# Staging of the last weight chunks, and the place and scratch buffer of the per-group mixing product, in the fused attention and FFN kernel

A Trainium2 kernel in raw Bass, reviewed for correctness before it was run.

## The reference

~~~python
import numpy as np
import jax
import jax.numpy as jnp
def _softmax(x, axis=-1):
    return jax.nn.softmax(x, axis=axis)
def _gelu(x):
    return jax.nn.gelu(x, approximate=True)
def _silu(x):
    return jax.nn.silu(x)
def _sigmoid(x):
    return jax.nn.sigmoid(x)
def _layernorm(x, axis=-1, eps=1e-05):
    m = jnp.mean(x, axis=axis, keepdims=True)
    v = jnp.var(x, axis=axis, keepdims=True)
    return (x - m) / jnp.sqrt(v + eps)
def _scatter_add(tgt, idx, src, axis=0):
    return tgt.at[idx].add(src)
def _segment_sum(src, seg, n):
    return jax.ops.segment_sum(src, seg, n)
kernel_name = 'mk_adaln_attn_ffn_d1_seqx_r8_fb44ea'
def setup_inputs(seed: int=0):
    np.random.seed(seed)
    _w = jnp.asarray
    def _rec_inputs():
        import jax
        import jax.numpy as jnp
        _rk = jax.random.key(seed)
        x = -0.000125 + 0.9999 * jax.random.normal(jax.random.fold_in(_rk, 1), (64, 32, 512), jnp.float32)
        _lenS = 32 - jax.random.randint(jax.random.fold_in(_rk, 7), (64,), 0, max(1, 32 // 4) + 1, jnp.int32)
        _lenS2 = 32 - jax.random.randint(jax.random.fold_in(_rk, 8), (64,), 0, max(1, 32 // 4) + 1, jnp.int32)
        cond_128 = 0.0061147 + 1.02565 * jax.random.normal(jax.random.fold_in(_rk, 11), (64, 128), jnp.float32)
        fside_S_0 = -0.022604 + 0.987366 * jax.random.normal(jax.random.fold_in(_rk, 12), (32,), jnp.float32)
        return (x, cond_128, fside_S_0)
    x, cond_128, fside_S_0 = _rec_inputs()
    def _L0_cond_setup():
        import jax, jax.numpy as jnp
        import numpy as np
        K = 8
        T = 1.0
        D_EMBD = 128
        IN_C = 32
        OUT_C = 32
        BS = 32
        H = 512
        HID = 128
        key = jax.random.key(seed)
        ks = jax.random.split(key, 10)
        s = lambda fan_in: 1.0 / np.sqrt(fan_in)
        return {'x': jax.random.normal(ks[0], (BS, IN_C, H), dtype=jnp.float32), 'embedding': jax.random.normal(ks[1], (BS, D_EMBD), dtype=jnp.float32), 'W0': jax.random.normal(ks[2], (D_EMBD, HID), dtype=jnp.float32) * s(D_EMBD), 'b0': jnp.zeros((HID,), dtype=jnp.float32), 'W1': jax.random.normal(ks[3], (HID, HID), dtype=jnp.float32) * s(HID), 'b1': jnp.zeros((HID,), dtype=jnp.float32), 'W2': jax.random.normal(ks[4], (HID, K), dtype=jnp.float32) * s(HID), 'b2': jnp.zeros((K,), dtype=jnp.float32), 'weight': jax.random.normal(ks[5], (K, OUT_C, IN_C, 1), dtype=jnp.float32) * s(IN_C), 'bias_k': jax.random.normal(ks[6], (K, OUT_C), dtype=jnp.float32) * 0.1}
    _L0_cond_all = _L0_cond_setup()
    _L0_cond_in = {k: v for k, v in _L0_cond_all.items() if k in ('W0', 'b0', 'W1', 'b1', 'W2', 'b2', 'weight', 'bias_k')}
    del _L0_cond_all
    def _L0_attn_setup():
        import jax, jax.numpy as jnp
        import numpy as np
        HIDDEN = 512
        NUM_HEADS = 32
        HEAD_DIM = HIDDEN // NUM_HEADS
        B, S = (2, 128)
        def _alibi_slopes(n):
            start = 2.0 ** (-2.0 ** (-(np.log2(n) - 3)))
            return np.array([start ** (i + 1) for i in range(n)], dtype=np.float32)
        key = jax.random.key(seed)
        k1, k2, k3, k4 = jax.random.split(key, 4)
        hidden_states = jax.random.normal(k1, (B, S, HIDDEN), jnp.float32)
        Wq = jax.random.normal(k2, (HIDDEN, HIDDEN), jnp.float32) * 0.02
        Wkv = jax.random.normal(k3, (HIDDEN, 2 * HEAD_DIM), jnp.float32) * 0.02
        Wo = jax.random.normal(k4, (HIDDEN, HIDDEN), jnp.float32) * 0.02
        return {'hidden_states': hidden_states, 'Wq': Wq, 'Wkv': Wkv, 'Wo': Wo}
    _L0_attn_all = _L0_attn_setup()
    _L0_attn_in = {k: v for k, v in _L0_attn_all.items() if k in ('Wq', 'Wkv', 'Wo')}
    del _L0_attn_all
    def _L0_cond2_setup():
        import jax, jax.numpy as jnp
        import numpy as np
        from jax import lax
        N, C_IN, L = (32, 32, 512)
        C_OUT, K, GROUPS = (32, 9, 4)
        C_DIM, PAD, STRIDE = (128, 4, 1)
        key = jax.random.key(seed)
        k1, k2, k3, k4, k5 = jax.random.split(key, 5)
        x = jax.random.normal(k1, (N, C_IN, L), dtype=jnp.float32)
        c = jax.random.normal(k2, (N, C_DIM), dtype=jnp.float32)
        weight = jax.random.normal(k3, (C_OUT, C_IN // GROUPS, K), dtype=jnp.float32)
        c_weight = jax.random.normal(k4, (C_OUT, C_DIM), dtype=jnp.float32)
        bias = jax.random.normal(k5, (C_OUT,), dtype=jnp.float32)
        return {'x': x, 'c': c, 'weight': weight, 'c_weight': c_weight, 'bias': bias}
    _L0_cond2_all = _L0_cond2_setup()
    _L0_cond2_in = {k: v for k, v in _L0_cond2_all.items() if k in ('weight', 'c_weight')}
    del _L0_cond2_all
    def _L0_ffn_setup():
        import jax, jax.numpy as jnp
        import numpy as np
        import math
        B, S, IN, OUT = (4, 256, 512, 512)
        E, R, K = (8, 64, 128)
        SCALE = 64.0 / 64.0
        MULTIPLIER = 1.0
        key = jax.random.key(seed)
        ks = jax.random.split(key, 6)
        return {'x': jax.random.normal(ks[0], (B, S, IN), jnp.float32), 'W_org': jax.random.normal(ks[1], (OUT, IN), jnp.float32) * 0.02, 'lora_down': jax.random.normal(ks[2], (E, IN, R), jnp.float32) * 0.02, 'lora_up': jax.random.normal(ks[3], (E, R, OUT), jnp.float32) * 0.02, 'lora_keys': jax.random.normal(ks[4], (E, K), jnp.float32), 'Wq': jax.random.normal(ks[5], (K, IN), jnp.float32) * 0.02}
    _L0_ffn_all = _L0_ffn_setup()
    _L0_ffn_in = {k: v for k, v in _L0_ffn_all.items() if k in ('W_org', 'lora_down', 'lora_up', 'lora_keys', 'Wq')}
    del _L0_ffn_all
    return {'x': x, 'cond_128': cond_128, 'fside_S_0': fside_S_0, 'L0_cond_W0': _L0_cond_in['W0'], 'L0_cond_b0': _L0_cond_in['b0'], 'L0_cond_W1': _L0_cond_in['W1'], 'L0_cond_b1': _L0_cond_in['b1'], 'L0_cond_W2': _L0_cond_in['W2'], 'L0_cond_b2': _L0_cond_in['b2'], 'L0_cond_weight': _L0_cond_in['weight'], 'L0_cond_bias_k': _L0_cond_in['bias_k'], 'L0_attn_Wq': _L0_attn_in['Wq'], 'L0_attn_Wkv': _L0_attn_in['Wkv'], 'L0_attn_Wo': _L0_attn_in['Wo'], 'L0_cond2_weight': _L0_cond2_in['weight'], 'L0_cond2_c_weight': _L0_cond2_in['c_weight'], 'L0_ffn_W_org': _L0_ffn_in['W_org'], 'L0_ffn_lora_down': _L0_ffn_in['lora_down'], 'L0_ffn_lora_up': _L0_ffn_in['lora_up'], 'L0_ffn_lora_keys': _L0_ffn_in['lora_keys'], 'L0_ffn_Wq': _L0_ffn_in['Wq']}
def reference(x, cond_128, fside_S_0, L0_cond_W0, L0_cond_b0, L0_cond_W1, L0_cond_b1, L0_cond_W2, L0_cond_b2, L0_cond_weight, L0_cond_bias_k, L0_attn_Wq, L0_attn_Wkv, L0_attn_Wo, L0_cond2_weight, L0_cond2_c_weight, L0_ffn_W_org, L0_ffn_lora_down, L0_ffn_lora_up, L0_ffn_lora_keys, L0_ffn_Wq):
    import jax
    import jax.numpy as jnp
    def _L0_cond_ref(x, embedding, W0, b0, W1, b1, W2, b2, weight, bias_k):
        import jax, jax.numpy as jnp
        import numpy as np
        K = 8
        T = 1.0
        D_EMBD = 128
        IN_C = 32
        OUT_C = 32
        BS = 32
        H = 512
        HID = 128
        h = jax.nn.gelu(embedding @ W0 + b0, approximate=False)
        h = jax.nn.gelu(h @ W1 + b1, approximate=False)
        att = jax.nn.softmax((h @ W2 + b2) / T, axis=-1)
        agg_w = jnp.einsum('bk,koi->boi', att, weight[..., 0])
        agg_b = att @ bias_k
        out = jnp.einsum('boi,bih->boh', agg_w, x) + agg_b[:, :, None]
        return out
    def _L0_attn_ref(hidden_states, Wq, Wkv, Wo):
        import jax, jax.numpy as jnp
        import numpy as np
        HIDDEN = 512
        NUM_HEADS = 32
        HEAD_DIM = HIDDEN // NUM_HEADS
        B, S = (2, 128)
        def _alibi_slopes(n):
            start = 2.0 ** (-2.0 ** (-(np.log2(n) - 3)))
            return np.array([start ** (i + 1) for i in range(n)], dtype=np.float32)
        b, s, h = hidden_states.shape
        scale = HEAD_DIM ** (-0.5)
        q = (hidden_states @ Wq).reshape(b, s, NUM_HEADS, HEAD_DIM)
        kv = hidden_states @ Wkv
        k, v = (kv[..., :HEAD_DIM], kv[..., HEAD_DIM:])
        scores = jnp.einsum('bqhd,bkd->bhqk', q, k) * scale
        pos = jnp.arange(s)
        slopes = jnp.asarray(_alibi_slopes(NUM_HEADS))
        bias = slopes[:, None, None] * (pos[None, None, :] - pos[None, :, None]).astype(jnp.float32)
        causal = pos[None, :] <= pos[:, None]
        scores = jnp.where(causal[None, None], scores + bias[None], -jnp.inf)
        attn = jax.nn.softmax(scores, axis=-1)
        out = jnp.einsum('bhqk,bkd->bqhd', attn, v).reshape(b, s, h)
        return out @ Wo
    def _L0_cond2_ref(x, c, weight, c_weight, bias):
        import jax, jax.numpy as jnp
        import numpy as np
        from jax import lax
        N, C_IN, L = (32, 32, 512)
        C_OUT, K, GROUPS = (32, 9, 4)
        C_DIM, PAD, STRIDE = (128, 4, 1)
        out = lax.conv_general_dilated(x, weight, window_strides=(STRIDE,), padding=[(PAD, PAD)], dimension_numbers=('NCH', 'OIH', 'NCH'), feature_group_count=GROUPS)
        ctx = jnp.einsum('nd,od->no', c, c_weight)
        out = out + ctx[:, :, None] + bias[None, :, None]
        return out
    def _L0_ffn_ref(x, W_org, lora_down, lora_up, lora_keys, Wq):
        import jax, jax.numpy as jnp
        import numpy as np
        import math
        B, S, IN, OUT = (4, 256, 512, 512)
        E, R, K = (8, 64, 128)
        SCALE = 64.0 / 64.0
        MULTIPLIER = 1.0
        base = jnp.einsum('bsi,oi->bso', x, W_org)
        q = jnp.einsum('bi,ki->bk', x.mean(axis=1), Wq)
        scores = jnp.einsum('bk,ek->be', q, lora_keys) / math.sqrt(K)
        coeffs = jax.nn.softmax(scores, axis=-1)
        h = jnp.einsum('bsi,eir->bser', x, lora_down)
        delta = jnp.einsum('be,bser,ero->bso', coeffs, h, lora_up)
        return base + delta * (SCALE * MULTIPLIER)
    x = x + _L0_attn_ref(_L0_cond_ref(x, cond_128, L0_cond_W0, L0_cond_b0, L0_cond_W1, L0_cond_b1, L0_cond_W2, L0_cond_b2, L0_cond_weight, L0_cond_bias_k), L0_attn_Wq, L0_attn_Wkv, L0_attn_Wo)
    x = x + _L0_ffn_ref(_L0_cond2_ref(x, cond_128, L0_cond2_weight, L0_cond2_c_weight, fside_S_0), L0_ffn_W_org, L0_ffn_lora_down, L0_ffn_lora_up, L0_ffn_lora_keys, L0_ffn_Wq)
    return x
_drawn_inputs = setup_inputs
def setup_inputs(seed=0):
    import zlib
    import numpy as np
    out = dict(_drawn_inputs(seed))
    spreads = {'L0_cond_b0': (0.0, 0.8), 'L0_cond_b1': (0.0, 2.0), 'L0_cond_b2': (0.0, 2.0)}
    factors = {'L0_cond_W0': 8.0,
     'L0_cond_W1': 8.0,
     'L0_cond_W2': 8.0,
     'L0_cond_weight': 2.714,
     'L0_cond_bias_k': 8.0,
     'L0_attn_Wq': 8.0,
     'L0_attn_Wkv': 2.918,
     'L0_attn_Wo': 2.903,
     'fside_S_0': 3.199}
    for name, (base, spread) in spreads.items():
        noise = np.random.default_rng([zlib.crc32(name.encode()), seed]).standard_normal(out[name].shape)
        drawn = base * np.exp(spread * noise) if base else spread * noise
        out[name] = jnp.asarray(drawn.astype(out[name].dtype))
    for name, factor in factors.items():
        out[name] = (out[name] * factor).astype(out[name].dtype)
    return out
~~~

## The kernel before

This version passed the check below.

Parts that the change does not touch are left out, as marked.

~~~python
import concourse.bass as bass
from concourse import mybir
from contextlib import ExitStack
F32 = mybir.dt.float32
F32R = mybir.dt.float32r
ALU = mybir.AluOpType
ACT = mybir.ActivationFunctionType
AX = mybir.AxisListType
P = 128
BATCH, SEQ, DIM = 64, 32, 512
TOK = BATCH * SEQ
GROUPS = 8
GT = TOK // GROUPS
GB = GT // SEQ
NQ = GT // P
PH = DIM // P
HEADS, HD = 32, 16
HC = P // HD
PAIRS = GB // 2
EXPERTS, RANK = 8, 64
MIX = 8
HI, LO = 0, 1
START = dict(sel=128, qmask=16, condT=64, w0=128, w1=128, w2=8, b0=1, b1=1, b2=8, bank_bias=128, bank_w=256, kdiag=8,
             cwT=128, fside=1)
KEEP = dict(alibi=256, kvscale=1, quad=4, lane=4, even=1, odd=1, keysT=8, wq2=512, ones=128, ident=128)
# ... lines 26 to 31 left out
START_AT, START_N = columns(START)
KEEP_AT, KEEP_N = columns(KEEP)
WEIGHTS = ["wq", "wo", "wd", "worg", "wu"]
def build(nc, x_d, start_d, keep_d, kvc_d, w_d, swap_d, out_d):
    ctx = ExitStack()
    with ctx:
        def sb(name, shape, dt=F32):
            return ctx.enter_context(nc.sbuf_tensor(name, shape, dt))
        def sem(name):
            return ctx.enter_context(nc.semaphore(name))
        W = {n: sb(n, [P, 2, PH, DIM], F32R) for n in WEIGHTS}
# ... lines 43 to 74 left out
        diag_att = aggb[:, DIM:DIM + BATCH // 4 * MIX]
        start = soft[:, 3:5, :].rearrange("p a b -> p (a b)")
        def st(name):
            a, b = START_AT[name]
            return start[:, a:b]
        def kp(name):
            a, b = KEEP_AT[name]
            return keep[:, a:b]
        def q_half(s, k):
            return q_x[:, s, :].rearrange("p (b c s) -> p b c s", b=GB, c=PH)[:, :, 2 * k:2 * k + 2, :]
        def av_part(half, q):
            return avbank[q][0:64].rearrange("p a (b h s) -> p (a b) h s", b=2, h=HC)[:, :, 4 * half:4 * half + 4]
        def o_part(s, half, q):
            return o_h[64 * half:64 * half + 64, s, :, q * P:(q + 1) * P].rearrange("p h (s b) -> p b h s", b=4)
        def yt_view(q):
            return ytbank[q].rearrange("p (b t o) -> p b t o", b=4, t=PH)
        def y_part(s, q):
            return c1_y[:, s, :, q * P:(q + 1) * P].rearrange("p t (o b) -> p b t o", b=4)
        ones = kp("ones")
        kvt = tmp[:, 0, 0:GT]
        kv_hl = soft[:, 3, :].bitcast(F32R).rearrange("p (s n) -> p s n", s=2)
        vnat = tmp[:, 1, :]
        kv_in = tmp[:, 0, 0:128].rearrange("p (t n) -> p t n", t=PH)
        def pb(name, banks=1):
            return ctx.enter_context(nc.psum_tensor(name, [P, banks, DIM], F32))
        feat, score, aux = pb("feat", 2), pb("score", 2), pb("aux", 2)
        rows = [pb(f"rows{q}") for q in range(NQ)]
        feat, sc = [feat[:, k, :] for k in range(2)], [score[:, k, :] for k in range(2)]
        row = [r[:, 0, :] for r in rows]
        small = aux[:, 1, :]
        ybank = [aux[:, 0, :], feat[0]]
        ytbank = [feat[1], aux[:, 0, :]]
        avbank = [score, aux]
        start_in, keep_in, kvc_in = sem("start_in"), sem("keep_in"), sem("kvc_in")
        stage_in = [sem(f"stage_in{u}") for u in range(5)]
        x_in, x1_in = sem("x_in"), [sem(f"x1_in{q}") for q in range(NQ)]
        k_spread = sem("k_spread")
        xph_in = [sem(f"xph_in{q}") for q in range(NQ)]
        out_done = [sem(f"out_done{q}") for q in range(NQ)]
        zeroed = sem("zeroed")
        w_hi, w_lo, kvc_hi, kvc_lo = sem("w_hi"), sem("w_lo"), sem("kvc_hi"), sem("kvc_lo")
        mlp_mm, mlp_act, mixs_dve, mixs_exp, bank_kept = (sem("mlp_mm"), sem("mlp_act"), sem("mixs_dve"),
                                                          sem("mixs_exp"), sem("bank_kept"))
        ctx_mm, ctx_done = sem("ctx_mm"), sem("ctx_done")
        agg_outer, agg_mm, agg_done = sem("agg_outer"), sem("agg_mm"), sem("agg_done")
        mix_prod, mix_red, mix_split, mix_ready = (sem("mix_prod"), sem("mix_red"), sem("mix_split"),
                                                   sem("mix_ready"))
        x_hi, x_lo = sem("x_hi"), sem("x_lo")
        c1_mm, c1_t, c1_hi, c1_lo = sem("c1_mm"), sem("c1_t"), sem("c1_hi"), sem("c1_lo")
        kv_mm, kv_t, kv_hi, kv_lo, v_tr, v_ready = (sem("kv_mm"), sem("kv_t"), sem("kv_hi"), sem("kv_lo"),
                                                    sem("v_tr"), sem("v_ready"))
        q_mm, q_hi, q_lo = sem("q_mm"), sem("q_hi"), sem("q_lo")
        s_mm, s_bias, s_max, s_sub, s_exp, s_sum, s_rec, s_norm, s_tr, p_hi, p_lo01, p_lo23 = (
            sem("s_mm"), sem("s_bias"), sem("s_max"), sem("s_sub"), sem("s_exp"), sem("s_sum"),
            sem("s_rec"), sem("s_norm"), sem("s_tr"), sem("p_hi"), sem("p_lo01"), sem("p_lo23"))
        av_mm, o_hi, o_lo = sem("av_mm"), sem("o_hi"), sem("o_lo")
        wo_mm, x1_add = sem("wo_mm"), sem("x1_add")
        xph_hi, xph_lo = sem("xph_hi"), sem("xph_lo")
        y_mm, y_t, yt_mm, y_sum, y_hi, y_lo = sem("y_mm"), sem("y_t"), sem("yt_mm"), sem("y_sum"), sem("y_hi"), sem("y_lo")
        co_mm, co_dve, co_exp = sem("co_mm"), sem("co_dve"), sem("co_exp")
        h_mm, h_t, h_hi, h_lo = sem("h_mm"), sem("h_t"), sem("h_hi"), sem("h_lo")
        out_mm, out_add = sem("out_mm"), sem("out_add")
        swap_out = [sem(f"swap_out{q}") for q in range(NQ)]
        swap_rows = [swap_d[q].rearrange("t i m j -> (i m) t j") for q in range(NQ)]
        swap_cols = [swap_d[q].rearrange("t i m j -> (t i) (m j)") for q in range(NQ)]
        x_g = x_d.rearrange("(g q p) c -> p g q c", q=NQ, p=P)
        out_g = out_d.rearrange("(g q p) c -> p g q c", q=NQ, p=P)
        NW = len(WEIGHTS) * PH
        X1_FREE = 3 * PH + 3
        SLOT = [n % 5 if n < X1_FREE else (n - X1_FREE) % 3 for n in range(NW)]
        def stage(n):
            return staging[:, SLOT[n], :] if SLOT[n] < 3 else x1[:, SLOT[n] - 3, :]
        def uses(n):
            before = [m for m in range(n) if SLOT[m] == SLOT[n]]
            return len(before) + 1, (before[-1] if before else None)
        NB4 = BATCH // 4
        CO = 9
        block = ctx.enter_context(nc.Block())
        @block.sync
        def _(sp):
            sp.dma_start(start[:, 0:START_N], start_d).then_inc(start_in, 16)
            def load_weight(n):
                before = uses(n)[1]
                if before is not None:
                    sp.wait_ge(w_hi, before + 1)
                    sp.wait_ge(w_lo, before + 1)
                name, c = WEIGHTS[n // PH], n % PH
                sp.dma_start(stage(n), w_d[name][:, c * DIM:(c + 1) * DIM]).then_inc(stage_in[SLOT[n]], 16)
            def spread_k(g, heads):
                sp.wait_ge(kv_hi, g + 1)
                sp.wait_ge(kv_lo, g + 1)
                for h in heads:
                    src = 32 * (h % 4)
                    sp.dma_start(kdiag[HD * h:HD * (h + 1), :, h, :].bitcast(F32),
                                 kv_hl[src:src + HD, :, :].bitcast(F32)).then_inc(k_spread, 16)
            def load_x(g):
                sp.dma_start(xin[:].rearrange("p (q c) -> p q c", q=NQ),
                             x_g[:, bass.ds(g, 1)].squeeze(1)).then_inc(x_in, 16)
            def load_x1(g, q):
                sp.dma_start(x1[:, q, :], x_g[:, bass.ds(g, 1), q].squeeze(1)).then_inc(x1_in[q], 16)
            def by_phase(b, g=None):
                for q in range(NQ):
                    sp.wait_ge(x1_add, NQ * b + q + 1)
                    sp.dma_start(swap_rows[q], x1[:, q, :].rearrange("p (t j) -> p t j", t=PH)).then_inc(swap_out[q], 16)
                for q in range(NQ):
                    sp.wait_ge(swap_out[q], 16 * (b + 1))
                    sp.dma_start(xin[:, q * DIM:(q + 1) * DIM], swap_cols[q]).then_inc(xph_in[q], 16)
                if g is not None:
                    spread_k(g, range(HC))
            def store(b, last):
                for q in range(NQ):
                    sp.wait_ge(out_add, NQ * b + q + 1)
                    sp.dma_start(out_g[:, bass.ds(b, 1), q].squeeze(1), x1[:, q, :]).then_inc(out_done[q], 16)
                for q in range(NQ):
                    sp.wait_ge(out_done[q], 16 * (b + 1))
                    if not last:
                        load_x1(b + 1, q)
            for n in range(14):
                load_weight(n)
            sp.wait_ge(zeroed, 3)
            spread_k(0, range(HC))
            sp.wait_ge(x_hi, 1)
            sp.wait_ge(x_lo, NQ)
            load_x(1)
            for n in range(14, 17):
                load_weight(n)
            sp.wait_ge(w_hi, X1_FREE)
            sp.wait_ge(w_lo, X1_FREE)
            for q in range(NQ):
                load_x1(0, q)
            for n in range(17, NW):
                load_weight(n)
            with sp.Fori(1, GROUPS - 1) as g:
                by_phase(g - 1, g)
                sp.wait_ge(xph_hi, NQ * g)
                sp.wait_ge(xph_lo, NQ * g)
                load_x(g + 1)
                store(g - 1, False)
            by_phase(GROUPS - 2, GROUPS - 1)
            store(GROUPS - 2, False)
            by_phase(GROUPS - 1)
            store(GROUPS - 1, True)
        @block.tensor
        def _(pe):
            def split_mm(out, a_hi, a_lo, b_hi, b_lo, first, last):
                pe.matmul(out, a_hi, b_hi, start=first, stop=False)
                pe.matmul(out, a_hi, b_lo, start=False, stop=False)
                return pe.matmul(out, a_lo, b_hi, start=False, stop=last)
            pe.wait_ge(start_in, 16)
            pe.matmul(small[:, 0:BATCH], st("w0"), st("condT"), start=True, stop=True).then_inc(mlp_mm, 1)
# ... lines 225 to 252 left out
            def kv_and_q(g):
# ... lines 254 to 262 left out
                mm.then_inc(kv_mm, 1)
                pe.wait_ge(w_hi, PH)
                pe.wait_ge(w_lo, PH)
                for c in range(PH):
                    for t in range(PH):
# ... lines 268 to 273 left out
            def scores(g, p):
# ... lines 275 to 278 left out
                if p >= 2:
                    pe.wait_ge(s_bias, PAIRS * g + p - 1)
                for b in (2 * p, 2 * p + 1):
                    qs = [q_x[:, s, b * P:(b + 1) * P] for s in (HI, LO)]
# ... lines 283 to 286 left out
            def attend(b, q):
                pe.wait_ge(v_ready, b + 1)
                pe.wait_ge(p_hi, PAIRS * b + 2 * q + 2)
                pe.wait_ge(p_lo01 if q == 0 else p_lo23, 2 * (b + 1))
                for m in range(4):
                    n = 4 * q + m
# ... lines 293 to 297 left out
            def out_proj(b):
                pe.wait_ge(w_hi, 2 * PH)
                pe.wait_ge(w_lo, 2 * PH)
                for q in range(NQ):
                    pe.wait_ge(o_hi, 2 * (NQ * b + q + 1))
# ... lines 303 to 320 left out
            def transpose_y(b, q, with_front):
# ... lines 322 to 324 left out
                for m in range(4):
                    mm = pe.transpose(ytbank[q][:, m * P:(m + 1) * P], tmp[:, q, m * P:(m + 1) * P], kp("ident"))
                mm.then_inc(yt_mm, 1)
            def coef_query(b):
# ... lines 329 to 337 left out
            def lora_down(b, k):
                pe.wait_ge(w_hi, 3 * PH)
                pe.wait_ge(w_lo, 3 * PH)
                pe.wait_ge(y_hi, NQ * (b + 1))
                pe.wait_ge(y_lo, NQ * (b + 1))
                for e in (2 * k, 2 * k + 1):
                    for t in range(PH):
                        ws = [W["wd"][:, s, t, e * P:(e + 1) * P] for s in (HI, LO)]
                        at = (e % 2) * GT
                        mm = split_mm(feat[k][:, at:at + GT], ws[HI], ws[LO],
                                      c1_y[:, HI, t, :], c1_y[:, LO, t, :], t == 0, t == PH - 1)
                mm.then_inc(h_mm, 1)
            def base(b, q):
                if q == 0:
                    pe.wait_ge(w_hi, 4 * PH)
                    pe.wait_ge(w_lo, 4 * PH)
                pe.wait_ge(y_hi, NQ * b + q + 1)
                pe.wait_ge(y_lo, NQ * b + q + 1)
                for t in range(PH):
                    ys = [c1_y[:, s, t, q * P:(q + 1) * P] for s in (HI, LO)]
                    split_mm(row[q], ys[HI], ys[LO], W["worg"][:, HI, t, :], W["worg"][:, LO, t, :],
                             t == 0, False)
            def lora_up(b):
                pe.wait_ge(w_hi, 5 * PH)
                pe.wait_ge(w_lo, 5 * PH)
                for k in range(2):
                    pe.wait_ge(h_hi, 2 * b + k + 1)
                    pe.wait_ge(h_lo, 2 * b + k + 1)
                    for q in range(NQ):
                        for e in (2 * k, 2 * k + 1):
                            hs = [o_h[:, s, e, q * P:(q + 1) * P] for s in (HI, LO)]
                            mm = split_mm(row[q], hs[HI], hs[LO], W["wu"][:, HI, e, :], W["wu"][:, LO, e, :],
                                          False, e == PH - 1)
                        if k == 1:
                            mm.then_inc(out_mm, 1)
            agg_part(0)
            mix(0)
            kv_and_q(0)
            for c in range(1, 4):
                agg_part(c)
            pe.wait_ge(zeroed, 3)
            pe.wait_ge(agg_done, 4)
            for p in range(PAIRS):
                scores(0, p)
            with pe.Fori(1, GROUPS) as g:
# ... lines 383 to 416 left out
        def _(act):
            def copy(out, in_):
                return act.activation(out, in_, ACT.Copy)
            act.dma_start(xin[:].rearrange("p (q c) -> p q c", q=NQ), x_g[:, 0]).then_inc(x_in, 16)
            act.dma_start(tmp[:, 0, :], kvc_d).then_inc(kvc_in, 16)
            act.dma_start(keep[:], keep_d).then_inc(keep_in, 16)
            def split_weight(n):
                act.wait_ge(stage_in[SLOT[n]], 16 * uses(n)[0])
                copy(W[WEIGHTS[n // PH]][:, HI, n % PH, :], stage(n)).then_inc(w_hi, 1)
            def x_split(g):
                act.wait_ge(x_in, 16 * (g + 1))
# ... lines 428 to 431 left out
            def c1_split(g):
                for k in range(2):
                    act.wait_ge(c1_t, 2 * g + k + 1)
                    copy(c1_y[:, HI, 2 * k:2 * k + 2, :].rearrange("p a b -> p (a b)"),
                         tmp[:, k, :]).then_inc(c1_hi, 1)
            def kv_split(g):
                act.wait_ge(kv_t, g + 1)
# ... lines 439 to 442 left out
            def exp(g, p):
                act.wait_ge(s_sub, PAIRS * g + p + 1)
                act.activation(soft[:, p % 3, :], soft[:, p % 3, :], ACT.Exp).then_inc(s_exp, 1)
            def probs_split(g, p):
                act.wait_ge(s_tr, PAIRS * g + p + 1)
                copy(probsT[:, HI, 2 * p:2 * p + 2].rearrange("p a b c -> p (a b c)"),
                     soft[:, 3 + p % 2, :]).then_inc(p_hi, 1)
            def o_split(b):
                for q in range(NQ):
# ... lines 452 to 465 left out
            def h_split(b, k):
                act.wait_ge(h_t, 2 * b + k + 1)
                copy(o_h[:, HI, 2 * k:2 * k + 2, :].rearrange("p a b -> p (a b)"),
                     tmp[:, k, :]).then_inc(h_hi, 1)
            def front_and_back(g, last):
                b = g - 1
                o_split(b)
# ... lines 473 to 496 left out
            copy(wkv[:, HI], kv_in.unsqueeze(2).to_broadcast((P, PH, 4, 2 * HD)))
            copy(wconv[:, HI].rearrange("p a b -> p (a b)"), tmp[:, 0, 128:512]).then_inc(kvc_hi, 1)
            act.wait_ge(mlp_mm, 2)
            act.activation(hmlp[:, 1, :], small[:, 0:BATCH], ACT.Gelu, bias=st("b1")).then_inc(mlp_act, 1)
            split_weight(0)
            split_weight(1)
            x_split(0)
            split_weight(2)
            act.wait_ge(mixs_dve, 3)
            act.activation(mixs[0:BATCH, 8:8 + MIX], mixs[0:BATCH, 0:MIX], ACT.Exp).then_inc(mixs_exp, 1)
            for n in range(3, 6):
                split_weight(n)
            aggb_copy(0)
            split_weight(6)
            c1_split(0)
            for n in range(7, 10):
                split_weight(n)
            act.wait_ge(agg_outer, 4)
            kv_split(0)
            split_weight(10)
            q_split(0, 0)
            split_weight(11)
            q_split(0, 1)
            for c in range(1, 4):
                aggb_copy(c)
            for n in range(12, 17):
                split_weight(n)
            exp(0, 0)
            exp(0, 1)
            act.wait_ge(s_mm, PAIRS)
            x_split(1)
            exp(0, 2)
            probs_split(0, 0)
            exp(0, 3)
            probs_split(0, 1)
            probs_split(0, 2)
            probs_split(0, 3)
            for n in range(17, NW):
                split_weight(n)
            with act.Fori(1, GROUPS - 1) as g:
                front_and_back(g, False)
            front_and_back(GROUPS - 1, True)
            b = GROUPS - 1
            o_split(b)
            for q in range(NQ):
                xph_split(b, q)
            for q in range(NQ):
                y_split(b, q)
            coef_exp(b)
            h_split(b, 0)
            h_split(b, 1)
        @block.gpsimd
        def _(pool):
            def lo_of(out, whole, hi):
                return pool.tensor_tensor(out, whole, hi.bitcast(F32), ALU.subtract)
            pool.memset(kdiag[:].bitcast(F32).rearrange("p a b c -> p (a b c)"), 0.0).then_inc(zeroed, 1)
            pool.memset(vdiag[:].bitcast(F32).rearrange("p s b z c d -> p (s b z c d)"), 0.0).then_inc(zeroed, 1)
            pool.memset(xphase[:, :, :, 0:P + 2:P + 1].bitcast(F32), 0.0).then_inc(zeroed, 1)
            def split_weight(n):
                pool.wait_ge(w_hi, n + 1)
                pool.wait_ge(w_lo, n)
                w = W[WEIGHTS[n // PH]]
                lo_of(w[:, LO, n % PH, :], stage(n), w[:, HI, n % PH, :]).then_inc(w_lo, 1)
            def x_split(g, q):
                pool.wait_ge(x_hi, g + 1)
                sl = slice(q * DIM, (q + 1) * DIM)
                lo_of(q_x[:, LO, sl], xin[:, sl], q_x[:, HI, sl]).then_inc(x_lo, 1)
            def mix_product(g, products):
                for q in range(NQ):
                    last = pool.tensor_tensor(
                        products[:, q * 256:(q + 1) * 256].rearrange("p (o k) -> p o k", k=MIX),
                        mix_att[:, bass.ds(NQ * g + q, 1), :].to_broadcast((P, SEQ, MIX)),
                        keep_bank[:].rearrange("p (o k) -> p o k", k=MIX), ALU.mult)
                last.then_inc(mix_prod, 1)
            def mix_diag(g):
                pool.wait_ge(mix_split, 2 * (g + 1))
                pool.tensor_tensor(
                    mixd[:].rearrange("p s q m o -> p (s q) m o"),
# ... lines 575 to 578 left out
            def c1_split(g):
                for k in range(2):
                    pool.wait_ge(c1_hi, 2 * g + k + 1)
                    sl = [c1_y[:, s, 2 * k:2 * k + 2, :].rearrange("p a b -> p (a b)") for s in (HI, LO)]
                    lo_of(sl[LO], tmp[:, k, :], sl[HI]).then_inc(c1_lo, 1)
            def v_spread(g):
                pool.wait_ge(zeroed, 3)
                pool.wait_ge(v_tr, g + 1)
                pool.tensor_tensor(
                    vdiag[:, :, :, 0].rearrange("p s b c d -> p (s b) c d"),
# ... lines 589 to 594 left out
            def s_subtract(g, p):
                pool.wait_ge(s_max, PAIRS * g + p + 1)
                s = heads(soft[:, p % 3, :])
                pool.tensor_tensor(s, s, smx[:, p, :].unsqueeze(2).to_broadcast((P, 2 * HC, SEQ)),
                                   ALU.subtract).then_inc(s_sub, 1)
            def probs_rest(g, p):
                pool.wait_ge(p_hi, PAIRS * g + p + 1)
                sl = [probsT[:, s, 2 * p:2 * p + 2].rearrange("p a b c -> p (a b c)") for s in (HI, LO)]
                lo_of(sl[LO], soft[:, 3 + p % 2, :], sl[HI]).then_inc(p_lo01, 1)
            def s_normalize(g, p):
                pool.wait_ge(s_rec, PAIRS * g + p + 1)
                s = heads(soft[:, p % 3, :])
                pool.tensor_tensor(s, s, srec[:, p, :].unsqueeze(2).to_broadcast((P, 2 * HC, SEQ)),
                                   ALU.mult).then_inc(s_norm, 1)
            pool.wait_ge(kvc_hi, 1)
            lo_of(wkv[:, LO], kv_in.unsqueeze(2).to_broadcast((P, PH, 4, 2 * HD)), wkv[:, HI])
            lo_of(wconv[:, LO].rearrange("p a b -> p (a b)"), tmp[:, 0, 128:512],
                  wconv[:, HI].rearrange("p a b -> p (a b)")).then_inc(kvc_lo, 1)
            x_split(0, 0)
            x_split(0, 1)
            pool.wait_ge(mixs_dve, 10)
            for c in range(4):
                pool.tensor_tensor(
                    aggb[:, c * DIM:(c + 1) * DIM].rearrange("p (q n) -> p q n", q=4),
                    attd[:, 4 * c:4 * c + 4].unsqueeze(2).to_broadcast((P, 4, P)),
                    st("bank_bias").unsqueeze(1).to_broadcast((P, 4, P)), ALU.mult).then_inc(agg_outer, 1)
                if c == 0:
                    pool.wait_ge(keep_in, 16)
                    mix_diag(0)
            v_spread(0)
            pool.wait_ge(kv_lo, 1)
            mix_product(1, tmp[:, 0, :])
            mix_diag(1)
            split_weight(12)
            s_subtract(0, 0)
            s_subtract(0, 1)
            s_normalize(0, 0)
            x_split(1, 0)
            s_subtract(0, 2)
            s_normalize(0, 1)
            s_subtract(0, 3)
            probs_rest(0, 0)
            s_normalize(0, 2)
            probs_rest(0, 1)
            s_normalize(0, 3)
            x_split(1, 1)
            for n in range(13, NW):
                split_weight(n)
            def body(g, last):
                c1_split(g)
                v_spread(g)
                s_subtract(g, 0)
                s_subtract(g, 1)
                s_normalize(g, 0)
                s_subtract(g, 2)
                s_normalize(g, 1)
                if not last:
                    x_split(g + 1, 0)
                s_subtract(g, 3)
                probs_rest(g, 0)
                s_normalize(g, 2)
                if not last:
                    pool.wait_ge(s_tr, PAIRS * g + 2)
                    mix_product(g + 1, soft[:, 1, :])
                probs_rest(g, 1)
                s_normalize(g, 3)
                if not last:
                    x_split(g + 1, 1)
                    mix_diag(g + 1)
            with pool.Fori(1, GROUPS - 1) as g:
                body(g, False)
            body(GROUPS - 1, True)
        @block.vector
        def _(dve):
            add, sub, mult = ALU.add, ALU.subtract, ALU.mult
            def heads(ap):
                return ap.rearrange("p (h k) -> p h k", k=SEQ)
            def split_weight(n):
                dve.wait_ge(w_hi, n + 1)
                w = W[WEIGHTS[n // PH]]
                dve.tensor_tensor(w[:, LO, n % PH, :], stage(n), w[:, HI, n % PH, :].bitcast(F32), sub)\
                   .then_inc(w_lo, 1)
            dve.wait_ge(start_in, 16)
            dve.tensor_copy(keep_bank[:], st("bank_w")).then_inc(bank_kept, 1)
            dve.wait_ge(ctx_mm, 1)
            dve.tensor_scalar(ctxb[:], sc[0][:, 0:BATCH], st("fside"), None, add).then_inc(ctx_done, 1)
            split_weight(0)
            split_weight(1)
            lg, B = mixs[0:BATCH], BATCH
            dve.wait_ge(mlp_mm, 3)
            dve.tensor_tensor(lg[:, 0:MIX], small[0:B, 0:MIX], st("b2")[0:B, :], add).then_inc(mixs_dve, 1)
            dve.wait_ge(mixs_dve, 1)
            dve.tensor_reduce(lg[:, 16:17], lg[:, 0:MIX], AX.X, ALU.max).then_inc(mixs_dve, 1)
            dve.wait_ge(mixs_dve, 2)
            dve.tensor_scalar(lg[:, 0:MIX], lg[:, 0:MIX], lg[:, 16:17], None, sub).then_inc(mixs_dve, 1)
            dve.wait_ge(mixs_exp, 1)
            dve.tensor_reduce(lg[:, 17:18], lg[:, 8:8 + MIX], AX.X, add).then_inc(mixs_dve, 1)
            dve.wait_ge(mixs_dve, 4)
            dve.reciprocal(lg[:, 18:19], lg[:, 17:18]).then_inc(mixs_dve, 1)
            dve.wait_ge(mixs_dve, 5)
# ... lines 695 to 703 left out
            dve.wait_ge(mixs_dve, 8)
            def mix_reduce(g, products):
                dve.wait_ge(mix_prod, g + 1)
                dve.tensor_reduce(mix_a[:].rearrange("p q o -> p (q o)"),
                                  products.rearrange("p (n k) -> p n k", k=MIX), AX.X, add)\
                   .then_inc(mix_red, 1)
                dve.wait_ge(mix_red, g + 1)
                if not (isinstance(g, int) and g == 0):
                    dve.wait_ge(c1_mm, 2 * g)
# ... lines 713 to 721 left out
            for q in range(NQ):
                last = dve.tensor_tensor(
                    soft[:, 1, q * 256:(q + 1) * 256].rearrange("p (o k) -> p o k", k=MIX),
                    mix_att[:, q:q + 1, :].to_broadcast((P, SEQ, MIX)),
                    keep_bank[:].rearrange("p (o k) -> p o k", k=MIX), mult)
            last.then_inc(mix_prod, 1)
            mix_reduce(0, soft[:, 1, :])
            for n in range(2, 7):
# ... lines 730 to 750 left out
            def xph_rest(b, q):
                dve.wait_ge(xph_hi, NQ * b + q + 1)
                dve.tensor_tensor(xphase[:, LO, 4 * q:4 * q + 4, 1:P + 1],
                                  xin[:, q * DIM:(q + 1) * DIM].rearrange("p (b j) -> p b j", b=4),
                                  xphase[:, HI, 4 * q:4 * q + 4, 1:P + 1].bitcast(F32), sub).then_inc(xph_lo, 1)
            def h_rest(b, k):
                dve.wait_ge(h_hi, 2 * b + k + 1)
                sl = [o_h[:, s, 2 * k:2 * k + 2, :].rearrange("p a b -> p (a b)") for s in (HI, LO)]
                dve.tensor_tensor(sl[LO], tmp[:, k, :], sl[HI].bitcast(F32), sub).then_inc(h_lo, 1)
            def s_biased(g, p, first):
                n = PAIRS * g + p
                dve.wait_ge(s_mm, n + 1)
                if p == 3:
                    dve.wait_ge(s_tr, n - 2)
                elif not first:
                    dve.wait_ge(s_tr, PAIRS * g)
                s = soft[:, p % 3, :]
                dve.tensor_tensor(s.rearrange("p (b n) -> p b n", b=2), sc[p % 2].rearrange("p (b n) -> p b n", b=2),
# ... lines 769 to 771 left out
            def s_total(g, p):
                n = PAIRS * g + p
                dve.wait_ge(s_exp, n + 1)
                dve.tensor_reduce(ssum[:, p, :], heads(soft[:, p % 3, :]), AX.X, add).then_inc(s_sum, 1)
                dve.wait_ge(s_sum, n + 1)
                dve.reciprocal(srec[:, p, :], ssum[:, p, :]).then_inc(s_rec, 1)
            def s_transpose(g, p, first):
# ... lines 779 to 783 left out
                else:
                    dve.wait_ge(p_lo01, 2 * g + p - 1)
                dve.transpose(soft[:, 3 + p % 2, :], soft[:, p % 3, :]).then_inc(s_tr, 1)
            def probs_rest(g, p):
                dve.wait_ge(p_hi, PAIRS * g + p + 1)
                sl = [probsT[:, s, 2 * p:2 * p + 2].rearrange("p a b c -> p (a b c)") for s in (HI, LO)]
                dve.tensor_tensor(sl[LO], soft[:, 3 + p % 2, :], sl[HI].bitcast(F32), sub).then_inc(p_lo23, 1)
            def o_rest(b, q):
                dve.wait_ge(o_hi, 2 * (NQ * b + q + 1))
# ... lines 793 to 795 left out
            def attn_residual(b):
                for q in range(NQ):
                    dve.wait_ge(x1_in[q], 16 * (b + 1))
                    dve.wait_ge(wo_mm, NQ * b + q + 1)
                    dve.tensor_tensor(x1[:, q, :], row[q], x1[:, q, :], add).then_inc(x1_add, 1)
            def y_context(b, with_front):
                for q in range(NQ):
# ... lines 803 to 837 left out
            def coef_3(b):
# ... lines 839 to 850 left out
                dve.scalar_tensor_tensor(out=coef[:, 1], in0=pairs[:, :, :, 1], scalar=kp("odd"),
                                         in1=coef[:, 0], op0=mult, op1=add).then_inc(co_dve, 1)
            def hidden(b, k):
                dve.wait_ge(h_mm, 2 * b + k + 1)
                dve.wait_ge(co_dve, CO * (b + 1))
# ... lines 856 to 862 left out
            def out_residual(b):
                for q in range(NQ):
                    dve.wait_ge(out_mm, NQ * b + q + 1)
                    dve.wait_ge(xph_in[q], 16 * (b + 1))
                    dve.tensor_tensor(x1[:, q, :], row[q], x1[:, q, :], add).then_inc(out_add, 1)
            c1_bias(0, True)
            for k in range(2):
                dve.wait_ge(c1_hi, k + 1)
                sl = [c1_y[:, s, 2 * k:2 * k + 2, :].rearrange("p a b -> p (a b)") for s in (HI, LO)]
                dve.tensor_tensor(sl[LO], tmp[:, k, :], sl[HI].bitcast(F32), sub).then_inc(c1_lo, 1)
            for n in range(7, 10):
                split_weight(n)
            dve.wait_ge(keep_in, 16)
            kv(0)
            split_weight(10)
            q_rest(0, 0)
            split_weight(11)
            q_rest(0, 1)
            mix_reduce(1, tmp[:, 0, :])
            s_biased(0, 0, True)
            s_biased(0, 1, True)
            s_total(0, 0)
            s_biased(0, 2, True)
            s_total(0, 1)
            s_transpose(0, 0, True)
            s_biased(0, 3, True)
            s_total(0, 2)
            s_transpose(0, 1, True)
            s_total(0, 3)
            s_transpose(0, 2, True)
            s_transpose(0, 3, True)
            probs_rest(0, 2)
            probs_rest(0, 3)
            def body(g, last):
                b = g - 1
                o_rest(b, 0)
                c1_bias(g, False)
                o_rest(b, 1)
                attn_residual(b)
                kv(g)
                for k in range(2):
                    if k == 0:
                        q_rest(g, k)
                    xph_rest(b, k)
                q_rest(g, 1)
                y_context(b, True)
                y_rest(b, 0)
                s_biased(g, 0, False)
                y_rest(b, 1)
                y_total(b)
                s_biased(g, 1, False)
                s_total(g, 0)
                s_biased(g, 2, False)
                coef_1(b)
                s_total(g, 1)
                coef_2(b)
                s_transpose(g, 0, False)
                coef_3(b)
                s_biased(g, 3, False)
                hidden(b, 0)
                s_transpose(g, 1, False)
                h_rest(b, 0)
                s_total(g, 2)
                hidden(b, 1)
                h_rest(b, 1)
                s_transpose(g, 2, False)
                s_total(g, 3)
                if not last:
                    mix_reduce(g + 1, soft[:, 1, :])
                s_transpose(g, 3, False)
                probs_rest(g, 2)
                probs_rest(g, 3)
                out_residual(b)
            with dve.Fori(1, GROUPS - 1) as g:
                body(g, False)
            body(GROUPS - 1, True)
            b = GROUPS - 1
            o_rest(b, 0)
            o_rest(b, 1)
            attn_residual(b)
            xph_rest(b, 0)
            xph_rest(b, 1)
            y_context(b, False)
            y_rest(b, 0)
            y_rest(b, 1)
            y_total(b)
            coef_1(b)
            coef_2(b)
            coef_3(b)
            for k in range(2):
                hidden(b, k)
                h_rest(b, k)
            out_residual(b)
def kernel(**inputs):
# ... lines 957 to 961 left out
    J = DIM // PH
    def by_phase(rows):
        return rows.reshape(J, PH, -1)
    def cols_by_phase(m):
        return m.reshape(m.shape[0], J, PH).transpose(0, 2, 1).reshape(m.shape[0], DIM)
# ... lines 967 to 1006 left out
    start = dict(
# ... lines 1008 to 1012 left out
        cwT=np.tile(a["L0_cond2_c_weight"].T, (1, PH)), fside=np.tile(a["fside_S_0"], PH).reshape(P, 1))
# ... lines 1014 to 1029 left out
    d = {k: nc.dram_tensor(k, v.shape, F32, kind="ExternalInput").ap() for k, v in arrays.items()}
    out = nc.dram_tensor("out", (TOK, DIM), F32, kind="ExternalOutput").ap()
    swap = nc.dram_tensor("swap", (NQ, PH, SEQ, 4, J), F32, kind="Internal").ap()
# ... lines 1033 to 1038 left out
~~~

## The change

The change loads the last three `wu` chunks earlier. Chunks 17 and 18 land in the two halves of `tmp` and chunk 19 in staging slot 2, so the weight preload no longer queues behind Pool's late splits. The low parts of these three chunks move from Pool to the Vector engine under a new semaphore, `wu_lo`. In the group loop the mixing product for the next group moves to the start of the body with `staging[:, 0, :]` as scratch. `soft[:, 1, :]` is then no longer shared, and the first LoRA hidden half is handled earlier on the Vector engine.

~~~diff
--- before.py
+++ after.py
@@ -105,14 +105,14 @@
         ybank = [aux[:, 0, :], feat[0]]
         ytbank = [feat[1], aux[:, 0, :]]
         avbank = [score, aux]
         start_in, keep_in, kvc_in = sem("start_in"), sem("keep_in"), sem("kvc_in")
-        stage_in = [sem(f"stage_in{u}") for u in range(5)]
+        stage_in = [sem(f"stage_in{u}") for u in range(7)]
         x_in, x1_in = sem("x_in"), [sem(f"x1_in{q}") for q in range(NQ)]
         k_spread = sem("k_spread")
         xph_in = [sem(f"xph_in{q}") for q in range(NQ)]
         out_done = [sem(f"out_done{q}") for q in range(NQ)]
-        zeroed = sem("zeroed")
+        zeroed, wu_lo = sem("zeroed"), sem("wu_lo")
         w_hi, w_lo, kvc_hi, kvc_lo = sem("w_hi"), sem("w_lo"), sem("kvc_hi"), sem("kvc_lo")
         mlp_mm, mlp_act, mixs_dve, mixs_exp, bank_kept = (sem("mlp_mm"), sem("mlp_act"), sem("mixs_dve"),
                                                           sem("mixs_exp"), sem("bank_kept"))
         ctx_mm, ctx_done = sem("ctx_mm"), sem("ctx_done")
@@ -139,12 +139,15 @@
         swap_cols = [swap_d[q].rearrange("t i m j -> (t i) (m j)") for q in range(NQ)]
         x_g = x_d.rearrange("(g q p) c -> p g q c", q=NQ, p=P)
         out_g = out_d.rearrange("(g q p) c -> p g q c", q=NQ, p=P)
         NW = len(WEIGHTS) * PH
-        X1_FREE = 3 * PH + 3
-        SLOT = [n % 5 if n < X1_FREE else (n - X1_FREE) % 3 for n in range(NW)]
+        SLOT = [n % 5 for n in range(NW)]
+        SLOT[17:20] = [5, 6, 2]
+        X1_FREE = 15
+        LAST_LO = 17
         def stage(n):
-            return staging[:, SLOT[n], :] if SLOT[n] < 3 else x1[:, SLOT[n] - 3, :]
+            u = SLOT[n]
+            return staging[:, u, :] if u < 3 else x1[:, u - 3, :] if u < 5 else tmp[:, u - 5, :]
         def uses(n):
             before = [m for m in range(n) if SLOT[m] == SLOT[n]]
             return len(before) + 1, (before[-1] if before else None)
         NB4 = BATCH // 4
@@ -197,14 +200,15 @@
             sp.wait_ge(x_lo, NQ)
             load_x(1)
             for n in range(14, 17):
                 load_weight(n)
+            sp.wait_ge(mix_red, 2)
+            for n in range(17, NW):
+                load_weight(n)
             sp.wait_ge(w_hi, X1_FREE)
             sp.wait_ge(w_lo, X1_FREE)
             for q in range(NQ):
                 load_x1(0, q)
-            for n in range(17, NW):
-                load_weight(n)
             with sp.Fori(1, GROUPS - 1) as g:
                 by_phase(g - 1, g)
                 sp.wait_ge(xph_hi, NQ * g)
                 sp.wait_ge(xph_lo, NQ * g)
@@ -357,10 +361,11 @@
                     ys = [c1_y[:, s, t, q * P:(q + 1) * P] for s in (HI, LO)]
                     split_mm(row[q], ys[HI], ys[LO], W["worg"][:, HI, t, :], W["worg"][:, LO, t, :],
                              t == 0, False)
             def lora_up(b):
-                pe.wait_ge(w_hi, 5 * PH)
-                pe.wait_ge(w_lo, 5 * PH)
+                pe.wait_ge(w_hi, NW)
+                pe.wait_ge(w_lo, LAST_LO)
+                pe.wait_ge(wu_lo, NW - LAST_LO)
                 for k in range(2):
                     pe.wait_ge(h_hi, 2 * b + k + 1)
                     pe.wait_ge(h_lo, 2 * b + k + 1)
                     for q in range(NQ):
@@ -524,16 +529,17 @@
             exp(0, 0)
             exp(0, 1)
             act.wait_ge(s_mm, PAIRS)
             x_split(1)
+            split_weight(17)
+            split_weight(18)
             exp(0, 2)
             probs_split(0, 0)
             exp(0, 3)
             probs_split(0, 1)
+            split_weight(19)
             probs_split(0, 2)
             probs_split(0, 3)
-            for n in range(17, NW):
-                split_weight(n)
             with act.Fori(1, GROUPS - 1) as g:
                 front_and_back(g, False)
             front_and_back(GROUPS - 1, True)
             b = GROUPS - 1
@@ -637,12 +643,16 @@
             s_normalize(0, 2)
             probs_rest(0, 1)
             s_normalize(0, 3)
             x_split(1, 1)
-            for n in range(13, NW):
+            for n in range(13, LAST_LO):
                 split_weight(n)
             def body(g, last):
+                if not last:
+                    mix_product(g + 1, staging[:, 0, :])
                 c1_split(g)
+                if not last:
+                    mix_diag(g + 1)
                 v_spread(g)
                 s_subtract(g, 0)
                 s_subtract(g, 1)
                 s_normalize(g, 0)
@@ -652,29 +662,25 @@
                     x_split(g + 1, 0)
                 s_subtract(g, 3)
                 probs_rest(g, 0)
                 s_normalize(g, 2)
-                if not last:
-                    pool.wait_ge(s_tr, PAIRS * g + 2)
-                    mix_product(g + 1, soft[:, 1, :])
                 probs_rest(g, 1)
                 s_normalize(g, 3)
                 if not last:
                     x_split(g + 1, 1)
-                    mix_diag(g + 1)
             with pool.Fori(1, GROUPS - 1) as g:
                 body(g, False)
             body(GROUPS - 1, True)
         @block.vector
         def _(dve):
             add, sub, mult = ALU.add, ALU.subtract, ALU.mult
             def heads(ap):
                 return ap.rearrange("p (h k) -> p h k", k=SEQ)
-            def split_weight(n):
+            def split_weight(n, done=w_lo):
                 dve.wait_ge(w_hi, n + 1)
                 w = W[WEIGHTS[n // PH]]
                 dve.tensor_tensor(w[:, LO, n % PH, :], stage(n), w[:, HI, n % PH, :].bitcast(F32), sub)\
-                   .then_inc(w_lo, 1)
+                   .then_inc(done, 1)
             dve.wait_ge(start_in, 16)
             dve.tensor_copy(keep_bank[:], st("bank_w")).then_inc(bank_kept, 1)
             dve.wait_ge(ctx_mm, 1)
             dve.tensor_scalar(ctxb[:], sc[0][:, 0:BATCH], st("fside"), None, add).then_inc(ctx_done, 1)
@@ -892,12 +898,16 @@
             s_transpose(0, 2, True)
             s_transpose(0, 3, True)
             probs_rest(0, 2)
             probs_rest(0, 3)
+            for n in range(LAST_LO, NW):
+                split_weight(n, wu_lo)
             def body(g, last):
                 b = g - 1
                 o_rest(b, 0)
                 c1_bias(g, False)
+                if not last:
+                    mix_reduce(g + 1, staging[:, 0, :])
                 o_rest(b, 1)
                 attn_residual(b)
                 kv(g)
                 for k in range(2):
@@ -917,19 +927,17 @@
                 s_total(g, 1)
                 coef_2(b)
                 s_transpose(g, 0, False)
                 coef_3(b)
+                hidden(b, 0)
                 s_biased(g, 3, False)
-                hidden(b, 0)
+                h_rest(b, 0)
                 s_transpose(g, 1, False)
-                h_rest(b, 0)
                 s_total(g, 2)
                 hidden(b, 1)
                 h_rest(b, 1)
                 s_transpose(g, 2, False)
                 s_total(g, 3)
-                if not last:
-                    mix_reduce(g + 1, soft[:, 1, :])
                 s_transpose(g, 3, False)
                 probs_rest(g, 2)
                 probs_rest(g, 3)
                 out_residual(b)
~~~

## The check

The check is the build for the chip, then a run in the instruction-level simulator with its race detector on. The run must end, and the outputs must be finite and agree with the reference within bounds. The ways it can end:

A. it passes
B. a data race: two accesses to the same memory (SBUF, PSUM or DRAM) that nothing orders, a PSUM bank conflict among them
C. a semaphore race: a wait that different increments can meet, or an increment or clear that is not ordered with a wait and can change what the wait sees
D. deadlock or hang: instructions wait on each other for ever, whether the build finds the cycle, the simulator stops, or the run times out
E. NaN or inf turns up in an output or on the way
F. wrong values: finite, but they differ from the reference by more than the check allows
G. a read of memory that was never written or still holds another tile's data, or an access out of bounds
H. the build refuses the kernel: no space, an operand or instruction that the hardware rules do not allow, or a check of the builder such as low-precision accumulation
I. the chip stops the program with an error

## The review, before the run

**Slots and counts.** `NW` is 20. `SLOT` becomes `n % 5` for 0 to 16, then 5, 6, 2.
- Chunk 19 follows 2, 7 and 12 in slot 2. `uses(19)` is therefore (4, 12): the load waits for `w_hi` and `w_lo` at 13, and ScalarE waits for 64 on `stage_in[2]`.
- Slots 5 and 6 are used once, with a wait of 16.
- The last x1 users are chunks 13 and 14, so `X1_FREE = 15` is exact for `load_x1(0, q)`.

**`w_lo` / `wu_lo`.** Vector raises `w_lo` to 12. Pool waits for `w_lo >= n` before each of 12 to 16, ending at 17. Vector alone raises `wu_lo` to 3. `lora_up` waits for 20, 17 and 3. The other visible `w_lo` waits need at most 16. No wait can be met by mixed increments.

**`tmp` before loads 17 and 18.** SP waits `mix_red >= 2`.
- That increment is the reduce that read `tmp[:, 0, :]`.
- The reduce waited for `mix_prod` 2, which Pool raises after `v_spread(0)`, the reader of `vnat` in `tmp[:, 1, :]`.
- `kvt` readers are closed by `pool.wait_ge(kv_lo, 1)`.

**`tmp` after the loads (least trusted).** `c1_bias(1, False)` writes `tmp` again.
- ScalarE's reads are closed, because Vector waits for `w_hi` up to 20.
- Vector's own reads in `split_weight(17, wu_lo)` and `split_weight(18, wu_lo)` are followed only by `split_weight(19, wu_lo)` and `o_rest(0, 0)` before that write. No visible wait on Vector follows from `wu_lo`.
- The order is the Vector queue alone. This is write-after-read on one strict-FIFO engine. The hazard that the Trainium skill's VectorE page measures on one engine is read-after-write.
- The kernel does elsewhere wait on its own semaphore for such a reuse: `if p == 3: dve.wait_ge(s_tr, n - 2)`. If the detector demands that for every same-engine pair, this spot is a race.

**`staging[:, 0, :]` in the loop.**
- Its last weight is chunk 15. Pool's `split_weight(16)` waits for `w_lo >= 16` and `w_hi >= 17`, which closes both readers before `mix_product(2, ...)`.
- On later trips Pool passes `mix_diag(g + 1)`, which needs `mix_split` at 2(g+2). That comes after the Vector reduce, so the next overwrite is ordered.

**Mix counts.** `mix_prod` is 1 from Vector, 2 from Pool's prologue, then 3 to 8 for g = 1 to 6. `mix_reduce(g + 1)` waits for g+2. Its `c1_mm` wait of 2(g+1) should already be met, since it runs after `c1_bias(g)`. That wait also proves `mix(g)` finished with `mixd` before `mix_diag(g + 1)` rewrites it. `mix_a` is protected because Pool runs `mix_diag(g)` before `mix_product(g + 1)`.

**Deadlock, prologue.** Load 17 needs `mix_reduce(1)`, which precedes every `s_biased(0, ...)` on Vector. Load 19 needs Pool's `split_weight(12)`, ahead of its softmax work. ScalarE's splits 17 and 18 therefore wait on nothing that needs `exp(0, 2)`. Split 19 precedes `probs_split(0, 2)`, so Vector's final splits find `w_hi` at 20.

**Deadlock, loop.** Pool's product has no wait ahead of it in the body. Vector then reduces, and Pool's `mix_diag` follows. The only backward dependency is on the previous trip.

**Hidden-half reorder.** `hidden(b, 0)` needs `h_mm` and `co_dve`. `scores(g, 3)` needs only `s_bias` 4g+2, so it does not need the moved `s_biased(g, 3)`. `h_rest(b, 0)` now precedes `s_transpose(g, 1)`. It would hang if ScalarE ran `probs_split(g, 1)` before `h_split(b, 0)`. Those ScalarE lines are not shown. The old Vector order produced `hidden(b, 0)` before that transpose, so the safe order is the natural one.

**Shapes and numerics.** Each scratch view used is 512 fp32 columns. The arithmetic is unchanged, and three added semaphores leave the total under the 256 on the core, of which some are reserved.

Chances: A 58, B 25, C 2, D 10, E 1, F 1, G 1, H 1, I 1.

Forecast: A.

## The result

The version failed with a data race.

~~~text
RaceCondition: Single-core race (core 0)
WRITE(tmp) without proper synchronization with prior op READ(tmp) which is DVE instruction #64, but this WRITE is only synchronized with DVE instructions through #61.
Prior Instruction I-1543 : DVE TensorTensor wait:S[w_hi]>=18 out=[dt.float32r@wu_set+2560:[[4096, 128], [1, 512]]] in=[dt.float32@tmp_set:[[1024, 128], [1, 512]], dt.float32@wu_set+512:[[4096, 128], [1, 512]]] op=AluOpType.subtract  update:S[wu_lo]++1
Current Instruction I-1569 : DVE TensorTensor out=[dt.float32@tmp_set:[[1024, 128], [1, 512]]] in=[dt.float32@feat_set:[[1024, 128], [1, 512]], dt.float32@aggb_set:R[DVE_tmp_1574][[2048, 128], [0, 2], [1, 256]]] op=AluOpType.add  update:S[c1_t]++1
~~~

## The repair

A later version passed the same check. Against the failing version:

~~~diff
--- before.py
+++ after.py
@@ -895,18 +895,19 @@
             s_total(0, 2)
             s_transpose(0, 1, True)
             s_total(0, 3)
             s_transpose(0, 2, True)
             s_transpose(0, 3, True)
             probs_rest(0, 2)
             probs_rest(0, 3)
             for n in range(LAST_LO, NW):
                 split_weight(n, wu_lo)
+            dve.wait_ge(wu_lo, NW - LAST_LO)
             def body(g, last):
                 b = g - 1
                 o_rest(b, 0)
                 c1_bias(g, False)
                 if not last:
                     mix_reduce(g + 1, staging[:, 0, :])
                 o_rest(b, 1)
                 attn_residual(b)
                 kv(g)
~~~

## Why

**The fault.** The change stages chunks 17 and 18 in `tmp`: `SLOT[17:20] = [5, 6, 2]` with `tmp[:, u - 5, :]` in `stage`. It also gives their low parts to the Vector engine, after its prologue work: `for n in range(LAST_LO, NW): split_weight(n, wu_lo)`. Vector therefore reads `tmp[:, 0, :]` and `tmp[:, 1, :]` just before the loop. The second call in the body, `c1_bias(g, False)`, overwrites them on the same engine. No semaphore wait on Vector stands between that shows the reads have finished.

**The prior instruction.** It waits for `S[w_hi]>=18`, so n = 17. It writes at `wu_set+2560`, which is 2048 for the LO half plus 512 for chunk 1. It reads `tmp_set` and raises `wu_lo`. This is `split_weight(17, wu_lo)`.

**The current instruction.** It adds `feat_set` and `aggb_set` into `tmp_set` and raises `c1_t`, so it is the first half of `c1_bias`. The split runs once, in the prologue, so the first write to follow it is that of trip g = 1.

**The number 61.** The split is Vector instruction #64. Counting back in the printed order, and taking each call as one instruction:
- `probs_rest(0, 3)` is #63 and `probs_rest(0, 2)` is #62.
- `s_transpose(0, 3, True)` is #61.

ScalarE's `probs_split(0, 3)` waits for that transpose through `s_tr` and raises `p_hi`. Vector's `probs_rest(0, 3)` waits for `p_hi`. That round trip is the newest proof Vector holds that one of its own instructions has completed. The count fits the message, but the message does not name #61.

**Why `wu_lo` comes too late.** Its only reader was `pe.wait_ge(wu_lo, NW - LAST_LO)` in `lora_up`. That result returns to Vector through `out_mm`, in `out_residual(b)`, the last call of the body. In trip g = 1 that is after `c1_bias(1, False)`. The older Vector read of `tmp`, in `h_rest`, is safe by this same path: `h_lo`, then `lora_up`, then `out_mm`, all before the next trip's `c1_bias`. The new reads sit one step outside that loop.

In the version before the change, chunks 17 to 19 used `staging` and Pool did their low parts, so this pair did not exist.

**The repair.** Its one added line, `dve.wait_ge(wu_lo, NW - LAST_LO)`, makes Vector wait for 3 on the semaphore that its own three splits raise on completion. All three reads have then ended before the loop starts. `split_weight(18, wu_lo)` is covered too. By the printed code it had the same exposure on `tmp[:, 1, :]`; the message names only the first pair.

This is a real order and not a way round the checker, and the later version passed. One wait suffices because the splits run once, before the loop. The third increment, for chunk 19 in `staging`, is not needed for `tmp`. A wait for 2 should do for this pair (not run).

Nothing else in the failing version had to change. The move of the mixing product, its scratch in `staging[:, 0, :]` and the `hidden(b, 0)` reorder all stayed in the version that passed.

## On a chip

Nothing shown establishes harm on a chip. The Trainium skill's VectorE page measures stale data for a read after a write on one engine, not for a write after a read, and here splits 18 and 19 and `o_rest(0, 0)` come between on a strict-FIFO queue. That page also says a next instruction that is not held starts earlier, and no page shown guarantees the queue's order alone for a write after a read.

## The review in hindsight

The review found the exact pair, called it "least trusted", and gave B 25, yet forecast A. Its premise was right: "The order is the Vector queue alone. This is write-after-read on one strict-FIFO engine." The step that went wrong is the weighing after it: the forecast took queue order to satisfy the detector for a write after a read, with the question left at "If the detector demands that for every same-engine pair, this spot is a race."

The code held strong evidence on that. The review itself quoted `if p == 3: dve.wait_ge(s_tr, n - 2)`. In `s_biased(0, 3, True)` that is a wait for `s_tr >= 1`, which `s_transpose(0, 0, True)` raises on Vector after reading `soft[:, 0, :]`, the buffer about to be rewritten. It is a same-engine write after read, guarded by the engine's own semaphore, in a version that passed.

The review had also rightly seen that no visible wait on Vector follows from `wu_lo`: its only waiter was `lora_up`, whose result reaches Vector at `out_residual`, after the write. So the outcome turned on the detector's rule alone. The rest of the review, on slots, counts and the moved mixing product, agrees with the repaired version passing.

## What to carry to other kernels

When a read of a shared buffer moves to another engine, find the next write to the buffer on any engine, that engine itself included, and name the semaphore wait or explicit drain before the write which proves the read complete. In this run the simulator's race detector did not take the Vector queue's order as that proof, even for a write after a read several instructions later. In a loop, check the first trip by itself: a round trip through other engines that closes the pair in later trips may not have happened yet. Where a passing kernel already waits on its own semaphore for such a reuse, treat that as the rule.
